# Moving one input of the one-hot build and of the message product from SBUF into spare PSUM columns

A Trainium2 kernel in raw Bass, reviewed for correctness before it was run.

## The reference

~~~python
import numpy as np
import jax
import jax.numpy as jnp
def _softmax(x, axis=-1):
    return jax.nn.softmax(x, axis=axis)
def _gelu(x):
    return jax.nn.gelu(x, approximate=True)
def _silu(x):
    return jax.nn.silu(x)
def _sigmoid(x):
    return jax.nn.sigmoid(x)
def _layernorm(x, axis=-1, eps=1e-05):
    m = jnp.mean(x, axis=axis, keepdims=True)
    v = jnp.var(x, axis=axis, keepdims=True)
    return (x - m) / jnp.sqrt(v + eps)
def _scatter_add(tgt, idx, src, axis=0):
    return tgt.at[idx].add(src)
def _segment_sum(src, seg, n):
    return jax.ops.segment_sum(src, seg, n)
kernel_name = 'mk_gnn_resnorm_d2_gnn_r8_b80844'
def setup_inputs(seed: int=0):
    np.random.seed(seed)
    _w = jnp.asarray
    def _rec_inputs():
        import jax
        import jax.numpy as jnp
        _gk = jax.random.key(seed)
        x = 1.875e-05 + 1 * jax.random.normal(jax.random.fold_in(_gk, 1), (6250, 96), jnp.float32)
        _s = jax.random.randint(jax.random.fold_in(_gk, 2), (100000,), 0, 6250, jnp.int32)
        _d = jax.random.randint(jax.random.fold_in(_gk, 3), (100000,), 0, 6250, jnp.int32)
        _loop = jnp.arange(6250, dtype=jnp.int32)
        src = jnp.concatenate([_s, _d, _loop])
        dst = jnp.concatenate([_d, _s, _loop])
        _o = jnp.argsort(dst, stable=True)
        src = src[_o]
        dst = dst[_o]
        edge_attr_96 = 5.93493e-05 + 1.00006 * jax.random.normal(jax.random.fold_in(_gk, 11), (206250, 96), jnp.float32)
        return (x, src, dst, edge_attr_96)
    x, src, dst, edge_attr_96 = _rec_inputs()
    def _L0_gnn_setup():
        import jax, jax.numpy as jnp
        import numpy as np
        N_NODES = 12500
        N_EDGES = 100000
        D = 96
        BN_EPS = 1e-05
        LEAKY_SLOPE = 0.01
        def _batch_norm(h, gamma, beta):
            mu = h.mean(axis=0)
            var = jnp.mean(jnp.square(h - mu), axis=0)
            return gamma * (h - mu) * jax.lax.rsqrt(var + BN_EPS) + beta
        def _forward(x, edge_index, W_self1, W_neigh1, W_pool, b_pool, W_self2, W_neigh2, g1, beta1, g2, beta2):
            src, dst = (edge_index[0], edge_index[1])
            n = x.shape[0]
            deg = jax.ops.segment_sum(jnp.ones((src.shape[0],), x.dtype), dst, num_segments=n)
            agg_sum = jax.ops.segment_sum(x[src], dst, num_segments=n)
            h_mean = agg_sum / jnp.maximum(deg, 1.0)[:, None]
            out1 = x @ W_self1 + h_mean @ W_neigh1
            out1 = _batch_norm(out1, g1, beta1)
            hp = jax.nn.relu(x @ W_pool + b_pool)
            agg_max = jax.ops.segment_max(hp[src], dst, num_segments=n)
            h_max = jnp.where(deg[:, None] > 0, agg_max, 0.0)
            out2 = x @ W_self2 + h_max @ W_neigh2
            out2 = _batch_norm(out2, g2, beta2)
            return jax.nn.leaky_relu(out1 + out2, negative_slope=LEAKY_SLOPE)
        key = jax.random.key(seed)
        ks = jax.random.split(key, 9)
        x = jax.random.normal(ks[0], (N_NODES, D), dtype=jnp.float32)
        edge_index = jax.random.randint(ks[1], (2, N_EDGES), 0, N_NODES, dtype=jnp.int64)
        s = 0.05
        return {'x': x, 'edge_index': edge_index, 'W_self1': jax.random.normal(ks[2], (D, D), dtype=jnp.float32) * s, 'W_neigh1': jax.random.normal(ks[3], (D, D), dtype=jnp.float32) * s, 'W_pool': jax.random.normal(ks[4], (D, D), dtype=jnp.float32) * s, 'b_pool': jax.random.normal(ks[5], (D,), dtype=jnp.float32) * s, 'W_self2': jax.random.normal(ks[6], (D, D), dtype=jnp.float32) * s, 'W_neigh2': jax.random.normal(ks[7], (D, D), dtype=jnp.float32) * s, 'g1': jnp.ones((D,), jnp.float32), 'beta1': jnp.zeros((D,), jnp.float32), 'g2': jnp.ones((D,), jnp.float32), 'beta2': jnp.zeros((D,), jnp.float32)}
    _L0_gnn_all = _L0_gnn_setup()
    _L0_gnn_in = {k: v for k, v in _L0_gnn_all.items() if k in ('W_self1', 'W_neigh1', 'W_pool', 'b_pool', 'W_self2', 'W_neigh2', 'g1', 'beta1', 'g2', 'beta2')}
    del _L0_gnn_all
    def _L1_gnn_setup():
        import jax, jax.numpy as jnp
        import numpy as np
        N_NODES = 6250
        N_EDGES = 100000
        IN_DIM = 96
        NUM_HEADS = 8
        HEAD_DIM = IN_DIM // NUM_HEADS
        key = jax.random.key(seed)
        ks = jax.random.split(key, 11)
        s = 1.0 / np.sqrt(IN_DIM)
        return {'x': jax.random.normal(ks[0], (N_NODES, IN_DIM), dtype=jnp.float32), 'edge_index': jax.random.randint(ks[1], (2, N_EDGES), 0, N_NODES, dtype=jnp.int64), 'edge_attr': jax.random.normal(ks[2], (N_EDGES, IN_DIM), dtype=jnp.float32), 'Wq': jax.random.normal(ks[3], (IN_DIM, IN_DIM), dtype=jnp.float32) * s, 'bq': jax.random.normal(ks[4], (IN_DIM,), dtype=jnp.float32) * s, 'Wk': jax.random.normal(ks[5], (IN_DIM, IN_DIM), dtype=jnp.float32) * s, 'bk': jax.random.normal(ks[6], (IN_DIM,), dtype=jnp.float32) * s, 'We': jax.random.normal(ks[7], (IN_DIM, IN_DIM), dtype=jnp.float32) * s, 'be': jax.random.normal(ks[8], (IN_DIM,), dtype=jnp.float32) * s, 'Wv': jax.random.normal(ks[9], (IN_DIM, IN_DIM), dtype=jnp.float32) * s, 'bv': jax.random.normal(ks[10], (IN_DIM,), dtype=jnp.float32) * s}
    _L1_gnn_all = _L1_gnn_setup()
    _L1_gnn_in = {k: v for k, v in _L1_gnn_all.items() if k in ('Wq', 'bq', 'Wk', 'bk', 'We', 'be', 'Wv', 'bv')}
    del _L1_gnn_all
    return {'x': x, 'src': src, 'dst': dst, 'edge_attr_96': edge_attr_96, 'L0_gnn_W_self1': _L0_gnn_in['W_self1'], 'L0_gnn_W_neigh1': _L0_gnn_in['W_neigh1'], 'L0_gnn_W_pool': _L0_gnn_in['W_pool'], 'L0_gnn_b_pool': _L0_gnn_in['b_pool'], 'L0_gnn_W_self2': _L0_gnn_in['W_self2'], 'L0_gnn_W_neigh2': _L0_gnn_in['W_neigh2'], 'L0_gnn_g1': _L0_gnn_in['g1'], 'L0_gnn_beta1': _L0_gnn_in['beta1'], 'L0_gnn_g2': _L0_gnn_in['g2'], 'L0_gnn_beta2': _L0_gnn_in['beta2'], 'L1_gnn_Wq': _L1_gnn_in['Wq'], 'L1_gnn_bq': _L1_gnn_in['bq'], 'L1_gnn_Wk': _L1_gnn_in['Wk'], 'L1_gnn_bk': _L1_gnn_in['bk'], 'L1_gnn_We': _L1_gnn_in['We'], 'L1_gnn_be': _L1_gnn_in['be'], 'L1_gnn_Wv': _L1_gnn_in['Wv'], 'L1_gnn_bv': _L1_gnn_in['bv']}
def reference(x, src, dst, edge_attr_96, L0_gnn_W_self1, L0_gnn_W_neigh1, L0_gnn_W_pool, L0_gnn_b_pool, L0_gnn_W_self2, L0_gnn_W_neigh2, L0_gnn_g1, L0_gnn_beta1, L0_gnn_g2, L0_gnn_beta2, L1_gnn_Wq, L1_gnn_bq, L1_gnn_Wk, L1_gnn_bk, L1_gnn_We, L1_gnn_be, L1_gnn_Wv, L1_gnn_bv):
    import jax
    import jax.numpy as jnp
    def _L0_gnn_ref(x, edge_index, W_self1, W_neigh1, W_pool, b_pool, W_self2, W_neigh2, g1, beta1, g2, beta2):
        import jax, jax.numpy as jnp
        import numpy as np
        N_NODES = 12500
        N_EDGES = 100000
        D = 96
        BN_EPS = 1e-05
        LEAKY_SLOPE = 0.01
        def _batch_norm(h, gamma, beta):
            mu = h.mean(axis=0)
            var = jnp.mean(jnp.square(h - mu), axis=0)
            return gamma * (h - mu) * jax.lax.rsqrt(var + BN_EPS) + beta
        def _forward(x, edge_index, W_self1, W_neigh1, W_pool, b_pool, W_self2, W_neigh2, g1, beta1, g2, beta2):
            src, dst = (edge_index[0], edge_index[1])
            n = x.shape[0]
            deg = jax.ops.segment_sum(jnp.ones((src.shape[0],), x.dtype), dst, num_segments=n)
            agg_sum = jax.ops.segment_sum(x[src], dst, num_segments=n)
            h_mean = agg_sum / jnp.maximum(deg, 1.0)[:, None]
            out1 = x @ W_self1 + h_mean @ W_neigh1
            out1 = _batch_norm(out1, g1, beta1)
            hp = jax.nn.relu(x @ W_pool + b_pool)
            agg_max = jax.ops.segment_max(hp[src], dst, num_segments=n)
            h_max = jnp.where(deg[:, None] > 0, agg_max, 0.0)
            out2 = x @ W_self2 + h_max @ W_neigh2
            out2 = _batch_norm(out2, g2, beta2)
            return jax.nn.leaky_relu(out1 + out2, negative_slope=LEAKY_SLOPE)
        return _forward(x, edge_index, W_self1, W_neigh1, W_pool, b_pool, W_self2, W_neigh2, g1, beta1, g2, beta2)
    def _L1_gnn_ref(x, edge_index, edge_attr, Wq, bq, Wk, bk, We, be, Wv, bv):
        import jax, jax.numpy as jnp
        import numpy as np
        N_NODES = 6250
        N_EDGES = 100000
        IN_DIM = 96
        NUM_HEADS = 8
        HEAD_DIM = IN_DIM // NUM_HEADS
        N = x.shape[0]
        H, D = (NUM_HEADS, HEAD_DIM)
        Q_h = (x @ Wq + bq).reshape(N, H, D)
        K_h = (x @ Wk + bk).reshape(N, H, D)
        V_h = (x @ Wv + bv).reshape(N, H, D)
        E = (edge_attr @ We + be).reshape(-1, H, D)
        src_idx = edge_index[0]
        dst_idx = edge_index[1]
        src = K_h[src_idx]
        dest = Q_h[dst_idx]
        score = src * dest / jnp.sqrt(jnp.asarray(D, x.dtype))
        score = score * E
        score = jnp.exp(jnp.clip(score.sum(-1, keepdims=True), -5.0, 5.0))
        msg = V_h[src_idx] * score
        wV = jax.ops.segment_sum(msg, dst_idx, num_segments=N)
        Z = jax.ops.segment_sum(score, dst_idx, num_segments=N)
        h_out = wV / (Z + 1e-06)
        return h_out.reshape(N, H * D)
    edge_index = jnp.stack([src, dst])
    x = _layernorm(x + _L0_gnn_ref(x, edge_index, L0_gnn_W_self1, L0_gnn_W_neigh1, L0_gnn_W_pool, L0_gnn_b_pool, L0_gnn_W_self2, L0_gnn_W_neigh2, L0_gnn_g1, L0_gnn_beta1, L0_gnn_g2, L0_gnn_beta2), axis=-1)
    x = _layernorm(x + _L1_gnn_ref(x, edge_index, edge_attr_96, L1_gnn_Wq, L1_gnn_bq, L1_gnn_Wk, L1_gnn_bk, L1_gnn_We, L1_gnn_be, L1_gnn_Wv, L1_gnn_bv), axis=-1)
    return x
_drawn_inputs = setup_inputs
def setup_inputs(seed=0):
    import zlib
    import numpy as np
    out = dict(_drawn_inputs(seed))
    spreads = {'L0_gnn_g1': (1.0, 0.2),
     'L0_gnn_beta1': (0.0, 0.1),
     'L0_gnn_g2': (1.0, 0.2),
     'L0_gnn_beta2': (0.0, 0.1)}
    factors = {'L0_gnn_b_pool': 41.174}
    for name, (base, spread) in spreads.items():
        noise = np.random.default_rng([zlib.crc32(name.encode()), seed]).standard_normal(out[name].shape)
        drawn = base * np.exp(spread * noise) if base else spread * noise
        out[name] = jnp.asarray(drawn.astype(out[name].dtype))
    for name, factor in factors.items():
        out[name] = (out[name] * factor).astype(out[name].dtype)
    return out
~~~

## The kernel before

This version passed the check below.

Parts that the change does not touch are left out, as marked.

~~~python
import concourse.bass as bass
from concourse import mybir
from contextlib import ExitStack
F32 = mybir.dt.float32
BF16 = mybir.dt.bfloat16
I32 = mybir.dt.int32
ALU = mybir.AluOpType
ACT = mybir.ActivationFunctionType
AX = mybir.AxisListType
N, D, E = 6250, 96, 206250
H = 8
HD = D // H
P = 128
J = 4
GE = P * J
FULL = E // GE
TAIL = E - FULL * GE
R = 4
TURNS = -(-(FULL + 1) // R)
NG = TURNS * R
W = 64
NT = -(-N // P)
NFULL = N // P
NTAIL = N - NFULL * P
NP = NT * P
K7 = 7
KC = K7 * P
NK = NT // K7
NCH = 14
CH = NP // NCH
LAST = N - (NCH - 1) * CH
TRANS = 3
XTURNS = 1 + -(-NT // (TRANS * R))
HALVES = ((0, 4), (4, K7))
KV_BANKS = (6, 7, 4, 5)
DSUM = D + 1
DMSG = D + H
PAD_DST = -1
EC = 125
NEC = E // EC
EPS = 1e-5
AHEAD = 4
def build(nc, x, src, dst, src_m, src_t, dst_m, dst_t, prv_m, prv_t, nxt_m, nxt_t, edge_attr, Ws1, Wn1, Wp, bp, Ws2, Wn2,
          g1, be1, g2, be2, Wq, bq, Wk, bk, We, be, Wv, bv, out):
    ctx = ExitStack()
    with ctx:
        def sb(name, shape, dt=F32):
            return ctx.enter_context(nc.sbuf_tensor(name, shape, dt))
        def sem(name):
            return ctx.enter_context(nc.semaphore(name))
        counts_row = nc.dram_tensor("counts_row", (NP,), F32, kind="Internal").ap()
        kv_table = nc.dram_tensor("kv_table", (NP, 2 * D), F32, kind="Internal").ap()
# ... lines 53 to 67 left out
        S = sb("S", [P, R, 2 * J, W])
        baseB = S[:, 0, :, :].rearrange("p j w -> p (j w)")[:, 0:NG]
        keepC = sb("keepC", [D, 2, GE], BF16)
        scan = sb("scan", [D, 2, GE])
        scanE = sb("scanE", [P, 2, J, D])
        ea = sb("ea", [P, R, J, D])
        xwin = sb("xwin", [DSUM, 2, W])
        qwin = sb("qwin", [W, 2, D])
        eaC = sb("eaC", [DSUM, 2, GE])
        xeC = eaC
        stC = scan[0:W, :, :]
        prod = sb("prod", [P, 2, J * D])
        sc = sb("sc", [P, 2, J * H])
        msg = sb("msg", [P, 2, J, DMSG])
        ident = sb("ident", [P, P])
        identb = sb("identb", [P, P], BF16)
        first_row = sb("first_row", [P, P])
        iotaW = sb("iotaW", [P, W])
        w_self1 = sb("w_self1", [D, D])
        w_neigh1 = sb("w_neigh1", [D, D])
        w_self2 = sb("w_self2", [D, D])
        w_neigh2 = sb("w_neigh2", [D, D])
        w_pool = sb("w_pool", [DSUM, D])
        w_kv = sb("w_kv", [DSUM, 2 * D])
        w_q = sb("w_q", [DSUM, D])
        w_e = sb("w_e", [DSUM, D])
        gb = sb("gb", [D, 4])
        eps_col = sb("eps_col", [P, 2])
        ones_col = sb("ones_col", [P, 1])
        warm = sb("warm", [1, 1])
        stats = sb("stats", [D, 2, NCH, 6])
        mv = sb("mv", [D, 2, 2])
        std = sb("std", [D, 2])
        rstd = sb("rstd", [D, 2])
        ga = sb("ga", [D, 2])
        sh = sb("sh", [D, 2])
        shs = sb("shs", [D, 1])
        small = keep[:, :, :].rearrange("p g j -> p (g j)").bitcast(F32)
        lnst = small[:, 0:K7 * 6].rearrange("p (k c) -> p k c", k=K7)
        lnmv = small[:, 64:64 + K7 * 2].rearrange("p (k c) -> p k c", k=K7)
        lnr = small[:, 192:192 + K7]
        lnb = small[:, 256:256 + K7]
        nz = small[:, 320:320 + K7 * H].rearrange("p (k h) -> p k h", k=K7)
        counts = small[:, 64:64 + NT]
        countsB = flat[0:D, 0:NP]
        hn = prod[:, :, :].rearrange("p b c -> p (b c)")[:, 0:K7 * D].rearrange("p (k c) -> p k c", k=K7)
        bad = sb("bad", [P, 2])
        flag_i = sb("flag_i", [1, 1], I32)
        ends_i = prod[0:1, 1, 0:2 * EC].rearrange("p (a c) -> p a c", a=2).bitcast(I32)
        hpT = flat[0:D, 0:NP]
        kT, qT, vT = flat[0:D, 0:NP], acc[0:D, 1, :], xT[0:D, :]
        kq = prod[0:D, 0, 0:EC]
        msgs = msg[0:DMSG, :, :, :].rearrange("p b j c -> p (b j c)")
        vE, weight, weighted = msgs[:, 0:EC], msgs[:, EC:2 * EC], msgs[:, 2 * EC:3 * EC]
        same_head = kvg[0:D, 0, :, :].rearrange("p j c -> p (j c)")[:, 0:DMSG]
        bank = [ctx.enter_context(nc.psum_tensor(f"bank{k}", [P, 512], F32)) for k in range(8)]
        s_x = [sem(f"s_x_part{k}") for k in range(NK)]
        s_w, s_wp, s_wb, s_gb = sem("s_w"), sem("s_wp"), sem("s_wb"), sem("s_gb")
        s_src, s_dst, s_prv, s_nxt = sem("s_src"), sem("s_dst"), sem("s_prv"), sem("s_nxt")
        s_kvtab, s_out = sem("s_kvtab"), sem("s_out")
        s_gat = [sem(f"s_gat{r}") for r in range(R)]
        s_kvg = [sem(f"s_kvg{r}") for r in range(R)]
        s_ea = [sem(f"s_ea{r}") for r in range(R)]
        s_tail = sem("s_tail")
        s_zero, s_pads, s_iden = sem("s_zero"), sem("s_pads"), sem("s_iden")
        s_v = sem("s_v")
        s_base, s_baseP, s_rel = sem("s_base"), sem("s_baseP"), sem("s_rel")
        s_ones = sem("s_ones")
        s_idx, s_free0, s_S, s_xe, s_xec, s_hpT = (sem("s_idx"), sem("s_free0"), sem("s_S"), sem("s_xe"),
                                                   sem("s_xec"), sem("s_hpT"))
        s_sum, s_scan, s_back, s_bcp, s_max, s_acc, s_accm = (sem("s_sum"), sem("s_scan"), sem("s_back"),
                                                              sem("s_bcp"), sem("s_max"), sem("s_acc"),
                                                              sem("s_accm"))
        s_deg, s_mean, s_lin, s_linc, s_bn, s_std = (sem("s_deg"), sem("s_mean"), sem("s_lin"), sem("s_linc"),
                                                     sem("s_bn"), sem("s_std"))
        s_stat, s_u, s_z, s_hN, s_lst, s_mv, s_sd, s_rs, s_nb, s_x1 = (
            sem("s_stat"), sem("s_u"), sem("s_z"), sem("s_hN"), sem("s_lst"), sem("s_mv"), sem("s_sd"), sem("s_rs"),
            sem("s_nb"), sem("s_x1"))
        s_h, s_row = sem("s_h"), sem("s_row")
        s_x1T, s_x1c, s_kv, s_kvD, s_kvA = sem("s_x1T"), sem("s_x1c"), sem("s_kv"), sem("s_kvD"), sem("s_kvA")
        s_idx2, s_S2, s_T, s_tc, s_EQ = sem("s_idx2"), sem("s_S2"), sem("s_T"), sem("s_tc"), sem("s_EQ")
        s_p1, s_p2, s_p3, s_clip, s_exp = sem("s_p1"), sem("s_p2"), sem("s_p3"), sem("s_clip"), sem("s_exp")
        s_msg, s_agg, s_acc2 = sem("s_msg"), sem("s_agg"), sem("s_acc2")
        s_Te, s_ec = sem("s_Te"), sem("s_ec")
        s_xw, s_q, s_qc = sem("s_xw"), sem("s_q"), sem("s_qc")
        s_bad, s_flag, s_flag_c = sem("s_bad"), sem("s_flag"), sem("s_flag_c")
        s_ends, s_used, s_edge, s_made0 = sem("s_ends"), sem("s_used"), sem("s_edge"), sem("s_made0")
        s_hp, s_hpc = sem("s_hp"), sem("s_hpc")
        s_ends2, s_used2, s_edge2, s_made1, s_kqv, s_kqvc, s_mask = (
            sem("s_ends2"), sem("s_used2"), sem("s_edge2"), sem("s_made1"), sem("s_kqv"), sem("s_kqvc"),
            sem("s_mask"))
        s_eaT, s_eaTc, s_eE, s_kq, s_kqe, s_dot, s_dotc, s_w2, s_wd = (
            sem("s_eaT"), sem("s_eaTc"), sem("s_eE"), sem("s_kq"), sem("s_kqe"), sem("s_dot"), sem("s_dotc"),
            sem("s_w2"), sem("s_wd"))
        s_tick = sem("s_tick")
        s_wv, s_nz, s_hn, s_add, s_lst2, s_mv2, s_sd2, s_rs2, s_nb2, s_fin = (
            sem("s_wv"), sem("s_nz"), sem("s_hn"), sem("s_add"), sem("s_lst2"), sem("s_mv2"), sem("s_sd2"),
            sem("s_rs2"), sem("s_nb2"), sem("s_fin"))
        def ready(i, r):
            return i * R + (r + 1 + AHEAD)
        def freed(i, r, depth):
            return i * R + (r + 1 + AHEAD - depth)
        def landed(i, r, per_turn):
            return (i + r // R) * per_turn + per_turn
        def wait_past(eng, s, value):
            if not (isinstance(value, int) and value <= 0):
                eng.wait_ge(s, value)
        def pipeline(eng, turn, lag, turns=TURNS, per=R, peel=0, between=()):
            peel = max(peel, -(-lag // per))
            for p in range(peel):
                turn(p, range(per), lambda r: p * per + r >= 0)
                for work in between[p:p + 1]:
# ... lines 180 to 195 left out
        def _(sp):
# ... lines 197 to 241 left out
            sp.wait_ge(s_row, 32)
            sp.dma_start(countsB, counts_row.rearrange("(a n) -> a n", a=1).to_broadcast([D, NP])
                         ).then_inc(s_row, 16)
            ea_v = edge_attr[0:FULL * GE, :].rearrange("(g p j) c -> p g (j c)", p=P, j=J)
# ... lines 246 to 297 left out
        def _(pool):
            pool.memset(xN[:, NFULL, :], 0.0).then_inc(s_zero, 1)
            pool.memset(ident[:, :], 0.0).then_inc(s_iden, 1)
            pool.memset(first_row[:, :], 1.0).then_inc(s_iden, 1)
            pool.iota(iotaW[:, :], pattern=[[1, W]], base=0, channel_multiplier=0,
                      allow_small_or_imprecise_dtypes=True).then_inc(s_iden, 1)
            pool.wait_ge(s_iden, 3)
# ... lines 305 to 345 left out
            with irregular(pool):
# ... lines 347 to 349 left out
                done = 1
                for base, sign in ((0, 1), (HD - 1, -1)):
                    for view, inner in ((same_head[:, 0:D].rearrange("p (h d) -> p h d", d=HD), [[0, HD]]),
                                        (same_head[:, D:DMSG], [])):
                        pool.affine_select(out=view, in_=view, compare_op=ALU.is_ge, fill=0.0, base=base,
                                           pattern=[[-sign * HD, H]] + inner, channel_multiplier=sign
                                           ).then_inc(s_mask, 1)
                        done += 1
# ... lines 358 to 363 left out
        def _(act):
# ... lines 365 to 369 left out
            act.copy(idx[:, :, :].rearrange("p r j -> p (r j)"), src_all[:, 0:R * J]).then_inc(s_idx, R + AHEAD)
            act.copy(acc[:, 1, :], eps_col[:, 1:2].to_broadcast([P, NP])).then_inc(s_free0, 1)
            act.copy(xT[D:DSUM, :], ones_col[D:DSUM, :].to_broadcast([1, NP]))
            act.copy(eaC[D:DSUM, :, :].rearrange("p b e -> p (b e)"), ones_col[D:DSUM, :].to_broadcast([1, 2 * GE]))
            def turn1(i, steps, live):
                def front_copy(r):
# ... lines 376 to 399 left out
            pipeline(act, linear(0, NCH), 0, NCH // 2, 2)
            act.wait_ge(s_bn, 1)
            act.activation(std[:, :], mv[:, :, 1], ACT.Sqrt, bias=eps_col[0:D, 0:1]).then_inc(s_std, 1)
            act.wait_ge(s_z, 1)
            def nodes(i, steps, live):
                def branch2(t):
                    o2 = acc[0:D, 1, bass.ds(t * KC, KC)]
                    act.activation(o2, o2, ACT.Identity, bias=shs[:, :], scale=ga[:, 1:2]).then_inc(s_u, 1)
                def transposed(t):
                    act.wait_ge(s_x1T, t + 1)
                    for h, (k0, k1) in enumerate(HALVES):
                        last = act.copy(xT[0:D, bass.ds(t * KC + k0 * P, (k1 - k0) * P)],
                                        bank[4 + h][0:D, 0:(k1 - k0) * P])
                    last.then_inc(s_x1c, 1)
                def copies(t):
                    for n, tiles in ((1, 2), (3, 1)):
                        act.wait_ge(s_kv, t * 4 + (n + 1))
                        act.copy(stage[:, bass.ds(t * K7 + 2 * n, tiles), :].rearrange("p a c -> p (a c)"),
                                 bank[KV_BANKS[n]][:, 0:tiles * 2 * D]).then_inc(s_kvA, 1)
                def normalize(t):
                    act.wait_ge(s_mv, t + 1)
                    act.activation(lnr[:, :], lnmv[:, :, 1:2].rearrange("p t a -> p (t a)"), ACT.Sqrt,
                                   bias=eps_col[:, 0:1]).then_inc(s_sd, 1)
                    act.wait_ge(s_nb, t + 1)
                    for k in range(K7):
                        last = act.activation(xN[:, bass.ds(t * K7 + k, 1), :].rearrange("p a c -> p (a c)"),
                                              node_rows(t, k), ACT.Identity,
                                              bias=lnb[:, k:k + 1], scale=lnr[:, k:k + 1])
                    last.then_inc(s_x1, 1)
                for r in steps:
                    if live(r):
                        branch2(i + r)
                    if live(r - 3):
                        transposed(i + (r - 3))
                    if live(r - 2):
                        normalize(i + (r - 2))
                    if live(r - 3):
                        copies(i + (r - 3))
            pipeline(act, nodes, 3, NK, 1, peel=NK)
            act.copy(idx[:, :, :].rearrange("p r j -> p (r j)"), src_all[:, 0:R * J]).then_inc(s_idx2, R + AHEAD)
            def turn2(i, steps, live):
                def window(r):
                    base = act.value_load(base_i[0:1, bass.ds(i * R + r, 1)], min_val=0, max_val=N - W)
                    act.wait_ge(s_q, freed(i, r, 2))
                    act.copy(xwin[:, r % 2, :], xT[:, bass.ds(base, W)]).then_inc(s_xw, 1)
                def T_copy(r):
                    act.wait_ge(s_Te, ready(i, r))
                    act.wait_ge(s_EQ, freed(i, r, 2))
                    act.copy(eaC[0:D, r % 2, :], bank[0][0:D, :]).then_inc(s_ec, 1)
                    act.wait_ge(s_T, ready(i, r))
                    act.copy(stC[:, r % 2, :], bank[1][0:W, :]).then_inc(s_tc, 1)
                def exp(r):
                    act.wait_ge(s_clip, ready(i, r))
                    act.wait_ge(s_agg, freed(i, r, 2))
                    act.activation(msg[:, r % 2, :, D:DMSG], sc[:, r % 2, :].rearrange("p (j h) -> p j h", j=J),
                                   ACT.Exp).then_inc(s_exp, 1)
                for r in steps:
                    if live(r):
                        window(r)
                        T_copy(r)
                    if live(r - 2):
                        copy_indices(act, i, r - 2, s_kvg, s_idx2)
                        exp(r - 2)
            pipeline(act, turn2, 2)
            with irregular(act):
                with act.Fori(0, NEC) as c:
                    act.wait_ge(s_eaT, c + 1)
                    act.copy(eaC[0:D, 0, 0:EC], bank[0][0:D, 0:EC]).then_inc(s_eaTc, 1)
                    act.wait_ge(s_dotc, c + 1)
                    act.activation(weight, weight, ACT.Exp).then_inc(s_w2, 1)
            def last_norm(i, steps, live):
                if live(-1):
                    t0 = i - 1
                    act.wait_ge(s_nb2, t0 + 1)
                    for k in range(K7):
                        t = t0 * K7 + k
                        row = xN[:, bass.ds(t, 1), :].rearrange("p a c -> p (a c)")
                        act.activation(row, row, ACT.Identity, bias=lnb[:, k:k + 1],
                                       scale=lnr[:, k:k + 1]).then_inc(s_fin, 1)
                if live(0):
                    wait_past(act, s_fin, i * K7)
                    act.wait_ge(s_mv2, i + 1)
                    act.activation(lnr[:, :],
                                   lnmv[:, :, 1:2].rearrange("p t a -> p (t a)"), ACT.Sqrt,
                                   bias=eps_col[:, 0:1]).then_inc(s_sd2, 1)
            pipeline(act, last_norm, 1, NK, 1)
        @block.vector
        def _(dve):
            steps = [0]
            def step(ins):
                steps[0] += 1
                ins.then_inc(s_v, 1)
                dve.wait_ge(s_v, steps[0])
            for s in (s_S, s_scan, s_acc, s_accm, s_S2, s_p1, s_p2, s_p3, s_clip, s_msg, s_acc2, s_qc):
                dve.sem_inc(s, AHEAD)
            pad = FULL * J
            dve.memset(src_all[:, pad:], 0).then_inc(s_pads, 1)
            dve.memset(dst_i[:, pad:], PAD_DST).then_inc(s_pads, 1)
            dve.memset(prv_i[:, pad:], PAD_DST - 1).then_inc(s_pads, 1)
            dve.memset(nxt_i[:, pad:], PAD_DST - 1).then_inc(s_pads, 1)
            dve.memset(kvg[:, :, :, D:DSUM], 1.0).then_inc(s_ones, 1)
            dve.memset(eps_col[:, 0:1], EPS)
            dve.memset(eps_col[:, 1:2], 0.0)
            dve.memset(ones_col[:, :], 1.0).then_inc(s_ones, 1)
            dve.memset(scan[:, 1, GE - 1:GE], 0.0)
            dve.memset(acc[:, 0, :], 0.0).then_inc(s_free0, 1)
            dve.wait_ge(s_dst, 48)
            dve.tensor_copy(tmpE[:, :, :], dst_i[:, :].rearrange("p (g j) -> p g j", j=J)).then_inc(s_base, 1)
            dve.wait_ge(s_base, 1)
            dve.wait_ge(s_baseP, 1)
            step(dve.tensor_scalar(baseB[:, :], bank[7][:, 0:NG], float(N - W), 0.0, ALU.min, ALU.max))
            dve.tensor_copy(base_i[:, :], baseB[0:1, :]).then_inc(s_base, 1)
            step(dve.tensor_tensor(rel[:, :, 0, :], tmpE[:, :, :],
                                   baseB[:, :].unsqueeze(2).to_broadcast([P, NG, J]), ALU.subtract))
            dve.wait_ge(s_prv, 48)
            before = prv_i[:, :].rearrange("p (g j) -> p g j", j=J)
            step(dve.tensor_tensor(keep[:, :, :], tmpE[:, :, :], before, ALU.is_equal))
            dve.wait_ge(s_nxt, 48)
            step(dve.tensor_tensor(spare, tmpE[:, :, :], nxt_i[:, :].rearrange("p (g j) -> p g j", j=J),
                                   ALU.not_equal))
            step(dve.scalar_tensor_tensor(out=spare, in0=rel[:, :, 0, :], scalar=1.0, in1=spare,
                                          op0=ALU.add, op1=ALU.mult))
            dve.tensor_scalar_add(rel[:, :, 1, :], spare, -1.0).then_inc(s_rel, 1)
            def one_hot(i, r, cols, s_used, s_made):
                dve.wait_ge(s_used, freed(i, r, R))
                dve.tensor_tensor(S[:, r % R, 0:cols * J, :], iotaW[:, :].unsqueeze(1).to_broadcast([P, cols * J, W]),
                                  rel[:, bass.ds(i * R + r, 1), 0:cols, :].rearrange("p a b j -> p (a b j)")
                                  .unsqueeze(2).to_broadcast([P, cols * J, W]),
                                  ALU.is_equal).then_inc(s_made, 1)
            dve.wait_ge(s_free0, 2)
            dve.wait_ge(s_rel, 1)
            dve.wait_ge(s_iden, 6)
            dve.wait_ge(s_base, 2)
            def turn1(i, steps, live):
                def running_max(r):
                    dve.wait_ge(s_hpT, ready(i, r))
                    dve.wait_ge(s_back, freed(i, r, 2))
                    dve.wait_ge(s_scan, freed(i, r, 1))
                    dve.tensor_tensor_scan(out=scan[:, r % 2, :], data0=keepC[:, r % 2, :],
                                           data1=bank[2 + r % 2][0:D, :],
                                           initial=scan[:, (r + 1) % 2, GE - 1:GE], op0=ALU.mult,
                                           op1=ALU.max).then_inc(s_scan, 1)
                def add_window(r, rows, m, s_part, s_own):
                    base = dve.value_load(base_i[0:1, bass.ds(i * R + r, 1)], min_val=0, max_val=N - W)
                    dve.wait_ge(s_part, ready(i, r))
                    dve.wait_ge(s_own, freed(i, r, 1))
                    a = acc[0:rows, m, bass.ds(base, W)]
                    dve.tensor_tensor(a, a, bank[6 + m][0:rows, 0:W], ALU.add).then_inc(s_own, 1)
                def features(i, r):
                    tiles = own_tiles(i, r)
                    if len(tiles):
                        dve.wait_ge(s_sum, ready(i, r))
                        dve.tensor_copy(xT[0:D, tiles[0] * P:(tiles[-1] + 1) * P], bank[6][0:D, W:W + len(tiles) * P])
                for r in steps:
                    if live(r - 1):
                        features(i, r - 1)
                        add_window(r - 1, DSUM, 0, s_sum, s_acc)
                    if live(r - 4):
                        add_window(r - 4, D, 1, s_max, s_accm)
                    if live(r):
                        one_hot(i, r, 2, s_max, s_S)
                    if live(r - 2):
                        running_max(r - 2)
            def count_descents():
                step(dve.scalar_tensor_tensor(out=spare, in0=before, scalar=0.0, in1=tmpE[:, :, :], op0=ALU.add,
                                              op1=ALU.is_gt, accum_out=bad[:, 0:1]))
            def count_outside():
                step(dve.tensor_scalar(spare, rel[:, :, 0, :], float(W - 1), 0.0, ALU.is_gt, ALU.add,
                                       accum_out=bad[:, 1:2]))
                dve.tensor_tensor(bad[:, 0:1], bad[:, 0:1], bad[:, 1:2], ALU.add).then_inc(s_bad, 1)
            pipeline(dve, turn1, 4, peel=XTURNS + 1, between=(count_descents, count_outside))
            dve.wait_ge(s_acc, NG + AHEAD)
            dve.wait_ge(s_accm, NG + AHEAD)
            dve.wait_ge(s_scan, NG + AHEAD)
            dve.wait_ge(s_flag, 1)
            dve.tensor_copy(flag_i[:, :], bank[7][0:1, 0:1]).then_inc(s_flag_c, 1)
            with irregular(dve):
                with dve.Fori(0, NCH) as c:
                    dve.wait_ge(s_hp, c + 1)
                    dve.tensor_scalar_max(hpT[:, bass.ds(c * CH, CH)], bank[0][0:D, 0:CH], 0.0).then_inc(s_hpc, 1)
                dve.wait_ge(s_hpc, NCH)
                dve.sem_inc(s_used, 1)
                dve.memset(acc[0:DSUM, :, :], 0.0).then_inc(s_edge, 2)
                with dve.Fori(0, NEC) as c:
                    dve.wait_ge(s_ends, c * 32 + 32)
                    dve.sem_inc(s_tick, 1)
                    with dve.Fori(0, EC) as e:
                        a, b = (dve.value_load(ends_i[0:1, n, bass.ds(e, 1)], min_val=0, max_val=N - 1)
                                for n in range(2))
# ... lines 589 to 597 left out
            dve.wait_ge(s_wb, 128)
            dve.tensor_scalar_mul(w_q[:, :], w_q[:, :], float(HD) ** -0.5)
            dve.wait_ge(s_row, 16)
            step(dve.tensor_scalar_max(counts, counts, 1.0))
            dve.reciprocal(counts, counts).then_inc(s_deg, 1)
            def mean(c):
                a = acc[0:D, 0, bass.ds(c * CH, CH)]
                dve.tensor_tensor(a, a, countsB[:, bass.ds(c * CH, CH)], ALU.mult).then_inc(s_mean, 1)
            def linear(m, first):
                def chunk(i, steps, live):
# ... lines 608 to 611 left out
                    for r in steps:
                        if m == 0 and live(r) and live(r - 2):
                            mean(i * 2 + r)
                        if live(r - 2):
                            c = i * 2 + (r - 2)
                            cols = LAST if isinstance(c, int) and c == NCH - 1 else CH
                            dve.wait_ge(s_linc, c + (first + 1))
                            dve.sem_inc(s_tick, 1)
                            dve.bn_stats(stats[:, m, bass.ds(c, 1), :].rearrange("p a c -> p (a c)"),
                                         acc[0:D, m, bass.ds(c * CH, cols)]).then_inc(s_stat, 1)
                return chunk
            pipeline(dve, linear(1, 0), 2, NCH // 2, 2)
            pipeline(dve, linear(0, NCH), 2, NCH // 2, 2)
            dve.wait_ge(s_stat, 2 * NCH)
            for m in range(2):
                step(dve.bn_aggr(mv[:, m, :], stats[:, m, :, :].rearrange("p n c -> p (n c)")))
            dve.sem_inc(s_bn, 1)
            dve.wait_ge(s_std, 1)
            dve.wait_ge(s_gb, 64)
            step(dve.reciprocal(rstd[:, :], std[:, :]))
            gv = gb[:, :].rearrange("p (m k) -> p m k", k=2)
            step(dve.tensor_tensor(ga[:, :], rstd[:, :], gv[:, :, 0], ALU.mult))
            step(dve.tensor_tensor(sh[:, :], ga[:, :], mv[:, :, 0], ALU.mult))
            step(dve.tensor_tensor(sh[:, :], gv[:, :, 1], sh[:, :], ALU.subtract))
            dve.tensor_tensor(shs[:, :], sh[:, 0:1], sh[:, 1:2], ALU.add).then_inc(s_z, 1)
            def layer_norm_stats(i, source, s_st, s_m):
# ... lines 638 to 677 left out
            def general_attention(dve):
# ... lines 679 to 685 left out
                dve.wait_ge(s_kqvc, NCH)
                dve.memset(msgs[D:DMSG, 0:EC], 1.0)
                dve.sem_inc(s_used2, 1)
                dve.memset(acc[0:DMSG, 0, :], 0.0).then_inc(s_edge2, 1)
                dve.wait_ge(s_edge2, 1)
                with dve.Fori(0, NEC) as c:
# ... lines 692 to 697 left out
                                          ALU.mult).then_inc(s_kq, 1)
                        dve.tensor_copy(vE[0:D, bass.ds(e, 1)], vT[:, bass.ds(a, 1)]).then_inc(s_kq, 1)
                    dve.wait_ge(s_kq, (c + 1) * (2 * EC))
                    dve.wait_ge(s_eE, c + 1)
                    dve.tensor_tensor(kq, kq, bank[1][0:D, 0:EC], ALU.mult).then_inc(s_kqe, 1)
                    dve.wait_ge(s_dot, c + 1)
                    dve.tensor_scalar(weight, bank[2][0:DMSG, 0:EC], 5.0, -5.0, ALU.min, ALU.max
                                      ).then_inc(s_dotc, 1)
                    dve.wait_ge(s_w2, c + 1)
                    dve.tensor_tensor(weighted, vE, weight, ALU.mult).then_inc(s_wd, 1)
                    dve.wait_ge(s_wd, c + 1)
                    dve.sem_inc(s_tick, 1)
                    with dve.Fori(0, EC) as e:
                        b = dve.value_load(ends_i[0:1, 1, bass.ds(e, 1)], min_val=0, max_val=N - 1)
                        dve.wait_ge(s_edge2, c * EC + e + 1)
                        dve.sem_inc(s_tick, 1)
                        to = acc[0:DMSG, 0, bass.ds(b, 1)]
                        dve.tensor_tensor(to, to, weighted[:, bass.ds(e, 1)], ALU.add).then_inc(s_edge2, 1)
                    dve.sem_inc(s_used2, 1)
                dve.wait_ge(s_edge2, E + 1)
                dve.sem_inc(s_made1, 1)
            def turn2(i, steps, live):
                def products_e(r):
                    b = r % 2
                    dve.wait_ge(s_kvg[r % R], landed(i, r, 16 * J))
                    dve.wait_ge(s_EQ, ready(i, r))
                    dve.wait_ge(s_p3, freed(i, r, 2))
                    dve.tensor_tensor(prod[:, b, :].rearrange("p (j c) -> p j c", j=J), kvg[:, r % R, :, 0:D],
                                      bank[2 + b][:, 0:J * D].rearrange("p (j c) -> p j c", j=J),
                                      ALU.mult).then_inc(s_p1, 1)
                def products_q(r):
                    b = r % 2
                    dve.wait_ge(s_p1, ready(i, r))
                    dve.tensor_tensor(prod[:, b, :], prod[:, b, :], bank[4 + b][:, 0:J * D],
                                      ALU.mult).then_inc(s_p2, 1)
                def head_sums(r):
                    b = r % 2
                    dve.wait_ge(s_p2, ready(i, r))
                    dve.wait_ge(s_exp, freed(i, r, 2))
                    dve.reduce_sum(sc[:, b, :], prod[:, b, :].rearrange("p (h d) -> p h d", d=HD),
                                   AX.X).then_inc(s_p3, 1)
                def queries(r):
                    dve.wait_ge(s_q, ready(i, r))
                    dve.wait_ge(s_agg, freed(i, r, 3))
                    dve.wait_ge(s_EQ, freed(i, r, 2))
                    dve.tensor_copy(qwin[:, r % 2, :], bank[6 + (r + 1) % 2][0:W, W:W + D]).then_inc(s_qc, 1)
                def clip(r):
                    b = r % 2
                    dve.wait_ge(s_p3, ready(i, r))
                    dve.tensor_scalar(sc[:, b, :], sc[:, b, :], 5.0, -5.0, ALU.min, ALU.max).then_inc(s_clip, 1)
                def message(r):
                    b = r % 2
                    dve.wait_ge(s_exp, ready(i, r))
                    dve.tensor_tensor(msg[:, b, :, 0:D].rearrange("p j (h d) -> p j h d", d=HD),
                                      kvg[:, r % R, :, D:2 * D].rearrange("p j (h d) -> p j h d", d=HD),
                                      msg[:, b, :, D:DMSG].unsqueeze(3).to_broadcast([P, J, H, HD]),
                                      ALU.mult).then_inc(s_msg, 1)
                def add_window(r):
                    base = dve.value_load(base_i[0:1, bass.ds(i * R + r, 1)], min_val=0, max_val=N - W)
                    dve.wait_ge(s_agg, ready(i, r))
                    dve.wait_ge(s_acc2, freed(i, r, 1))
                    a = acc[0:DMSG, 0, bass.ds(base, W)]
                    dve.tensor_tensor(a, a, bank[6 + r % 2][0:DMSG, 0:W], ALU.add).then_inc(s_acc2, 1)
                for r in steps:
                    if live(r):
                        one_hot(i, r, 1, s_agg, s_S2)
                    if live(r - 2):
                        products_e(r - 2)
                    if live(r - 2):
                        products_q(r - 2)
                    if live(r - 3):
                        message(r - 3)
                    if live(r - 2):
                        head_sums(r - 2)
                    if live(r - 4):
                        add_window(r - 4)
                    if live(r - 2):
                        clip(r - 2)
                    if live(r):
                        queries(r)
            pipeline(dve, turn2, 4)
            with irregular(dve):
                general_attention(dve)
            def last_norm(i, steps, live):
                parts = []
                for h, (k0, k1) in enumerate(HALVES):
                    rows = bank[i % 2 * 2 + h][:, 0:(k1 - k0) * DMSG]
                    parts.append((k0, k1, rows.rearrange("p (k c) -> p k c", c=DMSG)))
                if live(0):
                    dve.wait_ge(s_wv, i + 1)
                    wait_past(dve, s_hn, i * 2)
                    for k0, k1, rows in parts:
                        last = dve.tensor_scalar_add(nz[:, k0:k1, :], rows[:, :, D:DMSG], 1e-6)
                    last.then_inc(s_nz, 1)
                    dve.wait_ge(s_nz, i * 2 + 1)
                    dve.reciprocal(nz[:, :, :], nz[:, :, :]).then_inc(s_nz, 1)
                if live(-1):
                    t = i - 1
                    dve.wait_ge(s_add, t * 2 + 2)
                    wait_past(dve, s_mv2, t)
                    layer_norm_stats(t, lambda k: xN[:, t * K7 + k, :], s_lst2, s_mv2)
                if live(0):
                    dve.wait_ge(s_nz, i * 2 + 2)
                    wait_past(dve, s_add, i * 2)
                    for k0, k1, rows in parts:
                        dve.tensor_tensor(hn[:, k0:k1, :].rearrange("p k (h d) -> p k h d", d=HD),
                                          rows[:, :, 0:D].rearrange("p k (h d) -> p k h d", d=HD),
                                          nz[:, k0:k1, :].unsqueeze(3).to_broadcast([P, k1 - k0, H, HD]),
                                          ALU.mult).then_inc(s_hn, 1)
                    k0, k1 = HALVES[0]
                    own = xN[:, i * K7:i * K7 + k1, :]
# ... lines 809 to 814 left out
        def _(pe):
# ... lines 816 to 822 left out
            def turn1(i, steps, live):
                def front(r):
# ... lines 825 to 828 left out
                    for j in range(J):
                        last = pe.matmul(bank[1][0:D, j:GE:J],
                                         keep[:, bass.ds(i * R + r, 1), j].to_broadcast([P, D]), identb[:, :],
                                         start=True, stop=True)
                    last.then_inc(s_xe, 1)
# ... lines 834 to 934 left out
            def turn2(i, steps, live):
# ... lines 936 to 970 left out
                def aggregate(r):
# ... lines 972 to 974 left out
                    for j in range(J):
                        last = pe.matmul(bank[6 + b][0:DMSG, 0:W], msg[:, b, j, :], S[:, r % R, j, :],
                                         start=j == 0, stop=j == J - 1)
                    last.then_inc(s_agg, 1)
# ... lines 979 to 991 left out
            with irregular(pe):
# ... lines 993 to 999 left out
                with pe.Fori(0, NEC) as c:
# ... lines 1001 to 1004 left out
                    pe.wait_ge(s_kqe, c + 1)
                    pe.matmul(bank[2][0:DMSG, 0:EC], same_head, kq, start=True, stop=True).then_inc(s_dot, 1)
                    pe.wait_ge(s_dotc, c + 1)
                pe.wait_ge(s_made1, 1)
            for i in range(NK):
                wait_past(pe, s_hn, (i - 1) * 2)
                for k in range(K7):
                    at = (i * K7 + k) * P
                    last = pe.transpose(bank[i % 2 * 2 + k // 4][:, (k % 4) * DMSG:(k % 4 + 1) * DMSG], acc[0:DMSG, 0, at:at + P],
                                        ident[0:DMSG, 0:DMSG])
                last.then_inc(s_wv, 1)
_WEIGHTS = ['L0_gnn_W_self1', 'L0_gnn_W_neigh1', 'L0_gnn_W_pool', 'L0_gnn_b_pool', 'L0_gnn_W_self2', 'L0_gnn_W_neigh2',
            'L0_gnn_g1', 'L0_gnn_beta1', 'L0_gnn_g2', 'L0_gnn_beta2', 'L1_gnn_Wq', 'L1_gnn_bq', 'L1_gnn_Wk',
            'L1_gnn_bk', 'L1_gnn_We', 'L1_gnn_be', 'L1_gnn_Wv', 'L1_gnn_bv']
def kernel(**inputs):
# ... lines 1020 to 1034 left out
    for name, a in named:
        a = _np.ascontiguousarray(a)
        arrays[f"in_{name}_dram"] = a
        args.append(nc.dram_tensor(f"in_{name}_dram", a.shape, _mybir.dt.from_np(a.dtype), kind="ExternalInput").ap())
    args.append(nc.dram_tensor("out_0_dram", (N, D), _mybir.dt.float32, kind="ExternalOutput").ap())
# ... lines 1040 to 1042 left out
~~~

## The change

The one-hot comparison and the attention message product are the Vector instructions in the two edge loops that read two SBUF tensors, so they compete with GpSimd for the shared SBUF read interface. The change keeps a copy of the column iota in the last 64 columns of bank 7. It also has the Scalar engine write a second copy of the exponentiated scores into columns 384 to 415 of banks 2 and 3. Each Vector instruction then takes one input from PSUM and one from SBUF, while the aggregation matmul still reads the SBUF weights in `msg`.

~~~diff
--- before.py
+++ after.py
@@ -120,8 +120,10 @@
         msgs = msg[0:DMSG, :, :, :].rearrange("p b j c -> p (b j c)")
         vE, weight, weighted = msgs[:, 0:EC], msgs[:, EC:2 * EC], msgs[:, 2 * EC:3 * EC]
         same_head = kvg[0:D, 0, :, :].rearrange("p j c -> p (j c)")[:, 0:DMSG]
         bank = [ctx.enter_context(nc.psum_tensor(f"bank{k}", [P, 512], F32)) for k in range(8)]
+        iota_p = bank[7][:, 512 - W:512]
+        weight_p = [bank[2 + b][:, J * D:J * D + J * H].rearrange("p (j h) -> p j h", j=J) for b in range(2)]
         s_x = [sem(f"s_x_part{k}") for k in range(NK)]
         s_w, s_wp, s_wb, s_gb = sem("s_w"), sem("s_wp"), sem("s_wb"), sem("s_gb")
         s_src, s_dst, s_prv, s_nxt = sem("s_src"), sem("s_dst"), sem("s_prv"), sem("s_nxt")
         s_kvtab, s_out = sem("s_kvtab"), sem("s_out")
@@ -451,8 +453,10 @@
                 def exp(r):
                     act.wait_ge(s_clip, ready(i, r))
                     act.wait_ge(s_agg, freed(i, r, 2))
                     act.activation(msg[:, r % 2, :, D:DMSG], sc[:, r % 2, :].rearrange("p (j h) -> p j h", j=J),
+                                   ACT.Exp)
+                    act.activation(weight_p[r % 2], sc[:, r % 2, :].rearrange("p (j h) -> p j h", j=J),
                                    ACT.Exp).then_inc(s_exp, 1)
                 for r in steps:
                     if live(r):
                         window(r)
@@ -521,16 +525,17 @@
                                           op0=ALU.add, op1=ALU.mult))
             dve.tensor_scalar_add(rel[:, :, 1, :], spare, -1.0).then_inc(s_rel, 1)
             def one_hot(i, r, cols, s_used, s_made):
                 dve.wait_ge(s_used, freed(i, r, R))
-                dve.tensor_tensor(S[:, r % R, 0:cols * J, :], iotaW[:, :].unsqueeze(1).to_broadcast([P, cols * J, W]),
+                dve.tensor_tensor(S[:, r % R, 0:cols * J, :], iota_p[:, :].unsqueeze(1).to_broadcast([P, cols * J, W]),
                                   rel[:, bass.ds(i * R + r, 1), 0:cols, :].rearrange("p a b j -> p (a b j)")
                                   .unsqueeze(2).to_broadcast([P, cols * J, W]),
                                   ALU.is_equal).then_inc(s_made, 1)
             dve.wait_ge(s_free0, 2)
             dve.wait_ge(s_rel, 1)
             dve.wait_ge(s_iden, 6)
             dve.wait_ge(s_base, 2)
+            step(dve.tensor_copy(iota_p[:, :], iotaW[:, :]))
             def turn1(i, steps, live):
                 def running_max(r):
                     dve.wait_ge(s_hpT, ready(i, r))
                     dve.wait_ge(s_back, freed(i, r, 2))
@@ -749,9 +754,9 @@
                     b = r % 2
                     dve.wait_ge(s_exp, ready(i, r))
                     dve.tensor_tensor(msg[:, b, :, 0:D].rearrange("p j (h d) -> p j h d", d=HD),
                                       kvg[:, r % R, :, D:2 * D].rearrange("p j (h d) -> p j h d", d=HD),
-                                      msg[:, b, :, D:DMSG].unsqueeze(3).to_broadcast([P, J, H, HD]),
+                                      weight_p[b].unsqueeze(3).to_broadcast([P, J, H, HD]),
                                       ALU.mult).then_inc(s_msg, 1)
                 def add_window(r):
                     base = dve.value_load(base_i[0:1, bass.ds(i * R + r, 1)], min_val=0, max_val=N - W)
                     dve.wait_ge(s_agg, ready(i, r))
~~~

## The check

The check is the build for the chip, then a run in the instruction-level simulator with its race detector on. The run must end, and the outputs must be finite and agree with the reference within bounds. The ways it can end:

A. it passes
B. a data race: two accesses to the same memory (SBUF, PSUM or DRAM) that nothing orders, a PSUM bank conflict among them
C. a semaphore race: a wait that different increments can meet, or an increment or clear that is not ordered with a wait and can change what the wait sees
D. deadlock or hang: instructions wait on each other for ever, whether the build finds the cycle, the simulator stops, or the run times out
E. NaN or inf turns up in an output or on the way
F. wrong values: finite, but they differ from the reference by more than the check allows
G. a read of memory that was never written or still holds another tile's data, or an access out of bounds
H. the build refuses the kernel: no space, an operand or instruction that the hardware rules do not allow, or a check of the builder such as low-precision accumulation
I. the chip stops the program with an error

## The review, before the run

**Weights in banks 2 and 3 (highest risk).** `weight_p[b]` is columns 384:416 of `bank[2 + b]`. TensorE writes the edge projection for steps of the same parity into columns 0:384 of that bank. The bytes are disjoint but the bank is shared. The Trainium skill's PSUM page says two engines in one bank and quadrant at once collide even at different columns.

Before the change, bank 2+b passed back to TensorE once `products_e(r)` had raised `s_p1`. Now ScalarE writes the bank in `exp(r)` and VectorE reads it in `message(r)`, both later than `s_p1(r)`. No wait was added for TensorE.

Tracing step r against the projection of step r+2, which uses the same bank:
- ACT in its loop r+2 runs `T_copy(r+2)`, raising `s_ec` and `s_tc`, and only then `exp(r)`. These signals therefore precede the new write.
- DVE in its loop r+2 runs `clip(r)` and then `queries(r+2)`, which raises `s_qc`. `queries` waits on `s_q`, `s_agg` (r-1) and `s_EQ` (r), none of which follows `exp(r)`.
- `message(r)` runs in DVE loop r+3, after `products_e(r+1)`. That requires the projection of r+1, not r+2.

All the visible inputs of projection r+2 can thus be ready while `exp(r)` or `message(r)` uses the bank. Only TensorE's own order could close this, by issuing `aggregate(r)`, which depends on `s_msg(r)`, before projection r+2. The waits force `aggregate(r)` between projections r+1 and r+3 and leave its place relative to r+2 open. By availability, the projection would come first: its inputs are ready at the end of DVE loop r+2 and the message only in the middle of loop r+3. The TensorE lines are not shown.

**Iota in bank 7 (second risk).** `one_hot` reads `iota_p` on every step.
- Second loop: `one_hot(r)` waits for aggregate r-4. The query window of step r goes to `bank[6 + (r + 1) % 2]`, which is bank 7 for even r. Its write is ordered after the read if TensorE waits `s_S2(r)` before it. Aggregate r-3 shares that bank but needs `message(r-3)`, which follows `one_hot(r)`, so it is safe.
- First loop: the max aggregation of r-3 writes bank 7 after `s_accm(r-4)`, just before `one_hot(r)`. It is safe if TensorE first issues the sum that consumes S(r).

The old code plainly keeps engines apart by bank. `queries` waits `dve.wait_ge(s_agg, freed(i, r, 3))` although the columns differ.

**Contents of the spare columns.** NG is 404, so the base broadcast ends below column 448. KV copies use at most 384 columns and CH is 448, so chunk-sized outputs stop before the iota. The first loop's full-width use of banks 2 and 3 and the final 416-column transposes fall outside the weights' lifetime. `start=True` clears written bits and not data.

**Setup.** `step(dve.tensor_copy(iota_p[:, :], iotaW[:, :]))` follows the base read and `s_iden` 6, and waits for its own completion. No uninitialised read is visible.

**Semaphore counts.** `s_exp` still rises once per step, now on the second activation. The first finishes earlier in the same in-order queue, as other `last.then_inc` uses assume. `exp(r+2)` waits for aggregate r, which follows `message(r)`, so the weight copy is not overwritten early. No new cycle of waits appears.

**Operands and numerics.** Writes to PSUM are fp32. Each changed Vector instruction has one PSUM tensor input and one in SBUF. Both activations apply the same function to the same input, so values are unchanged.

The place that deserves least trust is `weight_p` in banks 2 and 3, against the next edge projection of the same parity.

A 17%, B 74%, C 1%, D 2%, E 1%, F 2%, G 1%, H 1%, I 1%.

Forecast: B

## The result

The version failed with a data race.

~~~text
PsumBankConflict: PSUM bank conflict (core 0): PE WRITE(bank7) and the earlier DVE READ(bank7) both use PSUM bank 7, partitions 0-31, and nothing orders them: the earlier instruction is DVE instruction #27 and engine PE is only synchronized with DVE instructions through #25. Two engines may not access one 2048-byte PSUM bank within the same 32-partition quadrant at the same time, reads included and whether or not their bytes overlap (here partitions 0-127 on DVE and 0-95 on PE): the bank is one single-ported RAM per partition and the hardware does not arbitrate. On trn2 the NEFF runs to completion and NRT reports TRAINIUM_NC_ERROR_TYPE_PSUM_COLLISION (NRT_EXEC_COMPLETED_WITH_ERR, code 1004), a colliding read can return corrupted data and a colliding Activation or DVE write is mostly dropped; measured for every pairing of a PE write, an Activation read or write and a DVE read or write in one block, clean across quadrants and across banks. Order the two with a semaphore wait, or put them on different banks. (neuron-cc's scheduler fences such pairs, in a pass concourse does not run; Tile serializes the accesses to each PSUM bank.)
Prior Instruction I-1510 : DVE TensorTensor wait:S[s_max]>=4 out=[dt.float32@S_set+1536:[[2048, 128], [1, 512]]] in=[dt.float32@bank7_set+448:[[512, 128], [0, 8], [1, 64]], dt.float32@rel_set+24:[[3232, 128], [1, 8], [0, 64]]] op=AluOpType.is_equal  update:S[s_S]++1
Current Instruction I-4212 :  PE Matmult wait:S[s_accm]>=4 out=[dt.float32@bank7_set:[[512, 96], [1, 64]]] in=[dt.float32@S_set+256:[[2048, 128], [1, 64]], dt.float32@scanE_set:[[768, 128], [1, 96]]] start_tensor_calc=True stop_tensor_calc=False tile_size=(128, 128) tile_position=(0, 0) 
~~~

## The repair

A later version passed the same check. Against the failing version:

~~~diff
--- before.py
+++ after.py
@@ -115,20 +115,18 @@
         flag_i = sb("flag_i", [1, 1], I32)
         ends_i = prod[0:1, 1, 0:2 * EC].rearrange("p (a c) -> p a c", a=2).bitcast(I32)
         hpT = flat[0:D, 0:NP]
         kT, qT, vT = flat[0:D, 0:NP], acc[0:D, 1, :], xT[0:D, :]
         kq = prod[0:D, 0, 0:EC]
         msgs = msg[0:DMSG, :, :, :].rearrange("p b j c -> p (b j c)")
         vE, weight, weighted = msgs[:, 0:EC], msgs[:, EC:2 * EC], msgs[:, 2 * EC:3 * EC]
         same_head = kvg[0:D, 0, :, :].rearrange("p j c -> p (j c)")[:, 0:DMSG]
         bank = [ctx.enter_context(nc.psum_tensor(f"bank{k}", [P, 512], F32)) for k in range(8)]
-        iota_p = bank[7][:, 512 - W:512]
-        weight_p = [bank[2 + b][:, J * D:J * D + J * H].rearrange("p (j h) -> p j h", j=J) for b in range(2)]
         s_x = [sem(f"s_x_part{k}") for k in range(NK)]
         s_w, s_wp, s_wb, s_gb = sem("s_w"), sem("s_wp"), sem("s_wb"), sem("s_gb")
         s_src, s_dst, s_prv, s_nxt = sem("s_src"), sem("s_dst"), sem("s_prv"), sem("s_nxt")
         s_kvtab, s_out = sem("s_kvtab"), sem("s_out")
         s_gat = [sem(f"s_gat{r}") for r in range(R)]
         s_kvg = [sem(f"s_kvg{r}") for r in range(R)]
         s_ea = [sem(f"s_ea{r}") for r in range(R)]
         s_tail = sem("s_tail")
         s_zero, s_pads, s_iden = sem("s_zero"), sem("s_pads"), sem("s_iden")
@@ -448,20 +446,18 @@
                     act.wait_ge(s_Te, ready(i, r))
                     act.wait_ge(s_EQ, freed(i, r, 2))
                     act.copy(eaC[0:D, r % 2, :], bank[0][0:D, :]).then_inc(s_ec, 1)
                     act.wait_ge(s_T, ready(i, r))
                     act.copy(stC[:, r % 2, :], bank[1][0:W, :]).then_inc(s_tc, 1)
                 def exp(r):
                     act.wait_ge(s_clip, ready(i, r))
                     act.wait_ge(s_agg, freed(i, r, 2))
                     act.activation(msg[:, r % 2, :, D:DMSG], sc[:, r % 2, :].rearrange("p (j h) -> p j h", j=J),
-                                   ACT.Exp)
-                    act.activation(weight_p[r % 2], sc[:, r % 2, :].rearrange("p (j h) -> p j h", j=J),
                                    ACT.Exp).then_inc(s_exp, 1)
                 for r in steps:
                     if live(r):
                         window(r)
                         T_copy(r)
                     if live(r - 2):
                         copy_indices(act, i, r - 2, s_kvg, s_idx2)
                         exp(r - 2)
             pipeline(act, turn2, 2)
@@ -520,27 +516,27 @@
             step(dve.tensor_tensor(keep[:, :, :], tmpE[:, :, :], before, ALU.is_equal))
             dve.wait_ge(s_nxt, 48)
             step(dve.tensor_tensor(spare, tmpE[:, :, :], nxt_i[:, :].rearrange("p (g j) -> p g j", j=J),
                                    ALU.not_equal))
             step(dve.scalar_tensor_tensor(out=spare, in0=rel[:, :, 0, :], scalar=1.0, in1=spare,
                                           op0=ALU.add, op1=ALU.mult))
             dve.tensor_scalar_add(rel[:, :, 1, :], spare, -1.0).then_inc(s_rel, 1)
             def one_hot(i, r, cols, s_used, s_made):
                 dve.wait_ge(s_used, freed(i, r, R))
-                dve.tensor_tensor(S[:, r % R, 0:cols * J, :], iota_p[:, :].unsqueeze(1).to_broadcast([P, cols * J, W]),
-                                  rel[:, bass.ds(i * R + r, 1), 0:cols, :].rearrange("p a b j -> p (a b j)")
-                                  .unsqueeze(2).to_broadcast([P, cols * J, W]),
-                                  ALU.is_equal).then_inc(s_made, 1)
+                for n in range(cols * J):
+                    last = dve.tensor_scalar(S[:, r % R, n, :], iotaW[:, :],
+                                             rel[:, bass.ds(i * R + r, 1), n // J, n % J:n % J + 1]
+                                             .rearrange("p a b -> p (a b)"), None, ALU.is_equal)
+                last.then_inc(s_made, 1)
             dve.wait_ge(s_free0, 2)
             dve.wait_ge(s_rel, 1)
             dve.wait_ge(s_iden, 6)
             dve.wait_ge(s_base, 2)
-            step(dve.tensor_copy(iota_p[:, :], iotaW[:, :]))
             def turn1(i, steps, live):
                 def running_max(r):
                     dve.wait_ge(s_hpT, ready(i, r))
                     dve.wait_ge(s_back, freed(i, r, 2))
                     dve.wait_ge(s_scan, freed(i, r, 1))
                     dve.tensor_tensor_scan(out=scan[:, r % 2, :], data0=keepC[:, r % 2, :],
                                            data1=bank[2 + r % 2][0:D, :],
                                            initial=scan[:, (r + 1) % 2, GE - 1:GE], op0=ALU.mult,
                                            op1=ALU.max).then_inc(s_scan, 1)
@@ -749,19 +745,19 @@
                 def clip(r):
                     b = r % 2
                     dve.wait_ge(s_p3, ready(i, r))
                     dve.tensor_scalar(sc[:, b, :], sc[:, b, :], 5.0, -5.0, ALU.min, ALU.max).then_inc(s_clip, 1)
                 def message(r):
                     b = r % 2
                     dve.wait_ge(s_exp, ready(i, r))
                     dve.tensor_tensor(msg[:, b, :, 0:D].rearrange("p j (h d) -> p j h d", d=HD),
                                       kvg[:, r % R, :, D:2 * D].rearrange("p j (h d) -> p j h d", d=HD),
-                                      weight_p[b].unsqueeze(3).to_broadcast([P, J, H, HD]),
+                                      msg[:, b, :, D:DMSG].unsqueeze(3).to_broadcast([P, J, H, HD]),
                                       ALU.mult).then_inc(s_msg, 1)
                 def add_window(r):
                     base = dve.value_load(base_i[0:1, bass.ds(i * R + r, 1)], min_val=0, max_val=N - W)
                     dve.wait_ge(s_agg, ready(i, r))
                     dve.wait_ge(s_acc2, freed(i, r, 1))
                     a = acc[0:DMSG, 0, bass.ds(base, W)]
                     dve.tensor_tensor(a, a, bank[6 + r % 2][0:DMSG, 0:W], ALU.add).then_inc(s_acc2, 1)
                 for r in steps:
                     if live(r):
~~~

## Which parts matter

Each of these was run through the same check:

- only the part of the repair at lines 457 to 458 (from `ACT.Exp)`) of the failing version: failed with a data race, as before
- only the part of the repair at lines 529 to 532 (from `dve.tensor_tensor(S[:, r % R, 0:cols * J, :], iota_p[:, :].unsqueeze(1`) of the failing version: failed with a data race ("PsumBankConflict: PSUM bank conflict (core 0): Activation WRITE(bank2) and the earlier PE WRITE(bank2) both use PSUM bank 2, partitions 0-31, and nothing orders them: the earlier instruction is PE instruction #8801 and engine Activation is only synchronized with PE instructions through #8793. Two engines may not access one 2048-byte PSUM bank within the same 32-partition quadrant at the same time, reads included and whether or not their bytes overlap (here partitions 0-127 on PE and 0-127 on Activation): the bank is one single-ported RAM per partition an")
- only the part of the repair at lines 537 to 537 (from `step(dve.tensor_copy(iota_p[:, :], iotaW[:, :]))`) of the failing version: read memory that it had not written, or went out of bounds ("RuntimeError: Attempt to read data for psum tensor bank7 (id: 8) accessed memory that's uninitialized")
- only the part of the repair at lines 758 to 758 (from `weight_p[b].unsqueeze(3).to_broadcast([P, J, H, HD]),`) of the failing version: failed with a data race, as before
- the repair without its part at lines 124 to 125 (from `iota_p = bank[7][:, 512 - W:512]`) of the failing version: passed the check

## Why

The fault is that `iota_p = bank[7][:, 512 - W:512]` puts a Vector operand of every step into a bank that TensorE writes. The change adds no wait between TensorE and the new reads of bank 7. The columns do not overlap: the matmul writes 0:64 and the iota sits at 448:512. The check counts whole banks per 32-partition quadrant.

**The two instructions.** The Vector instruction writes `S_set+1536`. One slot of `S` holds 8 × 64 = 512 elements, so this is slot 3. `rel_set+24` is group 3 at 8 elements per group. With `s_max` >= 0 + 3 + 1 + 4 - 4 = 4, it is `one_hot(3)` in the first loop.

The matmul reads `S_set+256`, the second half of slot 0, and `scanE` buffer 0. Its `s_accm` wait is 0 + 0 + 1 + 4 - 1 = 4. It is the max aggregation of step 0, and the Vector engine's priming `dve.sem_inc(s, AHEAD)` alone meets that wait.

**The order.** Vector program order in the first loop is:
- step 2: the sum `add_window` of step 1, then `one_hot(2)`, then `running_max(0)`
- step 3: the sum `add_window` of step 2, then `one_hot(3)`, then `running_max(1)`

The max aggregation of step 0 needs the scan from `running_max(0)`, which stands before `one_hot(3)`. Count the Vector compute instructions from the first memset, taking `features` to copy no tiles in the first turn (`own_tiles` is left out). The iota copy is then #19, `running_max(0)` #25 and `one_hot(3)` #27. These are the tool's two numbers: TensorE is ordered behind the scan and behind nothing later.

In general the scan and the `s_accm` signal that step r's aggregation needs both stand before `one_hot(r + 3)` on the Vector queue.

**A second, independent fault.** With only lines 529 to 532 repaired, the check goes past bank 7 and stops at "Activation WRITE(bank2) and the earlier PE WRITE(bank2)". That is the added `act.activation(weight_p[r % 2], ...)`. `exp(r)` waits on `s_clip(r)`, which follows `s_p1(r)` and `s_EQ(r)`, so the projection of step r itself is ordered. The unordered write is most likely the projection of step r + 2 in the same bank, but the excerpt does not identify it.

**What the repair does.** Lines 529 to 532 take the one-hot out of bank 7, and that run shows the first conflict gone. Lines 457 to 458 drop the Scalar write to banks 2 and 3; alone they fail as before, because bank 7 is met first. Each removes the access that a tool message named, and does not merely move it in time.

Line 758 must go with 457 to 458, since `message` would otherwise read columns that nobody fills with weights; that pairing was not run by itself. Line 537 alone produced the uninitialised read of bank 7. Once the one-hot reads `iotaW`, the copy serves nothing, and it raised nothing in the run that kept it beside lines 529 to 532. Lines 124 to 125 are unused names: the repair without their removal passed.

The switch to a loop of `dve.tensor_scalar` is not what cures the race. The version before the change passed with `tensor_tensor` on `iotaW`.

**Not settled.** No run isolates whether the read in `message` would conflict by itself, or whether the second loop's one-hot conflicts with the query windows in bank 7. Extra waits instead of a move back to SBUF were not run.

## On a chip

The fault can show on a chip when the two accesses overlap in time: the tool message and the Trainium skill's PSUM page say that the hardware does not arbitrate and that the run completes with status 1004, and the page adds that colliding readers mostly get wrong data. A damaged read of the iota would give wrong one-hot rows, and a Scalar weight write colliding in bank 2 could be mostly dropped. How often the accesses overlap on this kernel is not shown.

## The review in hindsight

The forecast was right. The step that decided it was holding the new operands to the bank rule: "The bytes are disjoint but the bank is shared."

Its second risk names the failing pair: "the max aggregation of r-3 writes bank 7 after `s_accm(r-4)`, just before `one_hot(r)`". With r = 3 that is the tool's matmul and Vector read. It left this open on TensorE's order, whose lines are left out. The visible Vector order could have sharpened it: `running_max(r - 3)` stands one step before `one_hot(r)`, so the scan the aggregation needs does not cover the read.

Its first risk, banks 2 and 3, proved a real second fault in the run with only lines 529 to 532 repaired. The review ranked banks 2 and 3 first; the check met bank 7 first, because it is used in the first loop, which does not make that ranking of risks wrong.

## What to carry to other kernels

When an operand moves into spare columns of a PSUM bank, list every engine that touches any column of that bank and find a wait for each pair, because the check and the chip both go by bank and quadrant. A wait on an existing semaphore does not by itself cover a new read placed after the awaited increment in the same queue. A wait that priming alone meets orders nothing issued after the priming, so work the first trips out with numbers. After one conflict is removed, look for the next: two independent ones stood in this change.
